# A change to a kernel

A Trainium2 kernel in Tile for eight cores. Each change is traced through the code before it is run; then its result is given, and at the end why.

## The reference

~~~python
import numpy as np
import jax
import jax.numpy as jnp
def _softmax(x, axis=-1):
    return jax.nn.softmax(x, axis=axis)
def _gelu(x):
    return jax.nn.gelu(x, approximate=True)
def _silu(x):
    return jax.nn.silu(x)
def _sigmoid(x):
    return jax.nn.sigmoid(x)
def _layernorm(x, axis=-1, eps=1e-05):
    m = jnp.mean(x, axis=axis, keepdims=True)
    v = jnp.var(x, axis=axis, keepdims=True)
    return (x - m) / jnp.sqrt(v + eps)
def _scatter_add(tgt, idx, src, axis=0):
    return tgt.at[idx].add(src)
def _segment_sum(src, seg, n):
    return jax.ops.segment_sum(src, seg, n)
kernel_name = 'mk_xattn_seq_d1_seqx_r4_17b4b7'
def setup_float32(seed: int=0):
    np.random.seed(seed)
    _w = jnp.asarray
    def _rec_inputs():
        import jax
        import jax.numpy as jnp
        _rk = jax.random.key(0)
        x = -0.000719 + 1.001 * jax.random.normal(jax.random.fold_in(_rk, 1), (8, 512, 320), jnp.float32)
        _lenS = 512 - jax.random.randint(jax.random.fold_in(_rk, 7), (8,), 0, max(1, 512 // 4) + 1, jnp.int32)
        _lenS2 = 512 - jax.random.randint(jax.random.fold_in(_rk, 8), (8,), 0, max(1, 512 // 4) + 1, jnp.int32)
        _ctx_2048P = jax.random.normal(jax.random.fold_in(_rk, 11), (8, 16, 512), jnp.float32)
        _ctx_2048c = jax.random.dirichlet(jax.random.fold_in(_rk, 511), 0.3 * jnp.ones((16,), jnp.float32), (8, 512))
        _ctx_2048t = jnp.einsum('bsk,bkd->bsd', _ctx_2048c, _ctx_2048P)
        _ctx_2048t = _ctx_2048t * jax.lax.rsqrt(jnp.mean(jnp.square(_ctx_2048t)) + 1e-12) * 0.953939
        ctx_2048 = 0.00257118 + 0.99863 * (_ctx_2048t + 0.3 * jax.random.normal(jax.random.fold_in(_rk, 611), (8, 512, 512), jnp.float32))
        fside_S_0 = jax.random.uniform(jax.random.fold_in(_rk, 12), (512,), jnp.float32, 0.0, 0.999706)
        return (x, ctx_2048, fside_S_0)
    x, ctx_2048, fside_S_0 = _rec_inputs()
    def _L0_xattn_setup():
        import jax, jax.numpy as jnp
        import numpy as np
        HEADS = 20
        NUM_TOKENS = 4
        IP_SCALE = 1.0
        SEM_SCALE = 0.5
        RESCALE = 1.0
        EPS = 1e-12
        def _l2norm(x, axis=-1):
            n = jnp.sqrt(jnp.sum(x * x, axis=axis, keepdims=True))
            return x / jnp.maximum(n, EPS)
        key = jax.random.key(0)
        ks = jax.random.split(key, 10)
        B, S, C = (2, 256, 320)
        T, E = (81, 512)
        inp = {'hidden_states': jax.random.normal(ks[0], (B, S, C), jnp.float32), 'encoder_hidden_states': jax.random.normal(ks[1], (B, T, E), jnp.float32), 'spatial_mask': jax.random.uniform(ks[2], (S,), jnp.float32), 'W_q': jax.random.normal(ks[3], (C, C), jnp.float32) * C ** (-0.5), 'W_k': jax.random.normal(ks[4], (E, C), jnp.float32) * E ** (-0.5), 'W_v': jax.random.normal(ks[5], (E, C), jnp.float32) * E ** (-0.5), 'W_k_ip': jax.random.normal(ks[6], (E, C), jnp.float32) * E ** (-0.5), 'W_v_ip': jax.random.normal(ks[7], (E, C), jnp.float32) * E ** (-0.5), 'W_out': jax.random.normal(ks[8], (C, C), jnp.float32) * C ** (-0.5), 'b_out': jnp.zeros((C,), jnp.float32)}
        return inp
    _L0_xattn_all = _L0_xattn_setup()
    _L0_xattn_in = {k: v for k, v in _L0_xattn_all.items() if k in ('W_q', 'W_k', 'W_v', 'W_k_ip', 'W_v_ip', 'W_out', 'b_out')}
    del _L0_xattn_all
    return {'x': x, 'ctx_2048': ctx_2048, 'fside_S_0': fside_S_0, 'L0_xattn_W_q': _L0_xattn_in['W_q'], 'L0_xattn_W_k': _L0_xattn_in['W_k'], 'L0_xattn_W_v': _L0_xattn_in['W_v'], 'L0_xattn_W_k_ip': _L0_xattn_in['W_k_ip'], 'L0_xattn_W_v_ip': _L0_xattn_in['W_v_ip'], 'L0_xattn_W_out': _L0_xattn_in['W_out'], 'L0_xattn_b_out': _L0_xattn_in['b_out']}
def reference_float32(x, ctx_2048, fside_S_0, L0_xattn_W_q, L0_xattn_W_k, L0_xattn_W_v, L0_xattn_W_k_ip, L0_xattn_W_v_ip, L0_xattn_W_out, L0_xattn_b_out):
    import jax
    import jax.numpy as jnp
    def _L0_xattn_ref(hidden_states, encoder_hidden_states, spatial_mask, W_q, W_k, W_v, W_k_ip, W_v_ip, W_out, b_out):
        import jax, jax.numpy as jnp
        import numpy as np
        HEADS = 20
        NUM_TOKENS = 4
        IP_SCALE = 1.0
        SEM_SCALE = 0.5
        RESCALE = 1.0
        EPS = 1e-12
        def _l2norm(x, axis=-1):
            n = jnp.sqrt(jnp.sum(x * x, axis=axis, keepdims=True))
            return x / jnp.maximum(n, EPS)
        B, S, C = hidden_states.shape
        H = HEADS
        Dh = C // H
        attn_scale = Dh ** (-0.5)
        residual = hidden_states
        text_ehs = encoder_hidden_states[:, :-NUM_TOKENS]
        ip_ehs = encoder_hidden_states[:, -NUM_TOKENS:]
        def heads(x):
            return x.reshape(B, -1, H, Dh).transpose(0, 2, 1, 3)
        q = heads(hidden_states @ W_q)
        k_t = heads(text_ehs @ W_k)
        v_t = heads(text_ehs @ W_v)
        scores_t = jnp.einsum('bhsd,bhtd->bhst', q, k_t) * attn_scale
        probs_t = jax.nn.softmax(scores_t, axis=-1)
        text_out = jnp.einsum('bhst,bhtd->bhsd', probs_t, v_t)
        text_out = text_out.transpose(0, 2, 1, 3).reshape(B, S, C)
        k_ip = heads(ip_ehs @ W_k_ip)
        v_ip = heads(ip_ehs @ W_v_ip)
        attn_scores = jnp.einsum('bhsd,bhnd->bhsn', q, k_ip) * attn_scale
        qsem = jnp.einsum('bhst,bte->bhse', probs_t, text_ehs)
        qsem = _l2norm(qsem)
        ip_n = _l2norm(ip_ehs)
        sem = jnp.einsum('bhse,bne->bhsn', qsem, ip_n)
        sem = jax.lax.stop_gradient(sem)
        fused = attn_scores + SEM_SCALE * sem
        probs_ip = jax.nn.softmax(fused, axis=-1)
        probs_ip = probs_ip * spatial_mask[None, None, :, None]
        ip_out = jnp.einsum('bhsn,bhnd->bhsd', probs_ip, v_ip)
        ip_out = ip_out.transpose(0, 2, 1, 3).reshape(B, S, C)
        out = text_out + IP_SCALE * ip_out
        out = out @ W_out + b_out
        out = out + residual
        return out / RESCALE
    x = _L0_xattn_ref(x, ctx_2048, fside_S_0, L0_xattn_W_q, L0_xattn_W_k, L0_xattn_W_v, L0_xattn_W_k_ip, L0_xattn_W_v_ip, L0_xattn_W_out, L0_xattn_b_out)
    return x
_drawn_inputs = setup_float32
def setup_float32(seed=0):
    import zlib
    import numpy as np
    out = dict(_drawn_inputs(seed))
    spreads = {'L0_xattn_b_out': (0.0, 0.1)}
    factors = {}
    for name, (base, spread) in spreads.items():
        noise = np.random.default_rng([zlib.crc32(name.encode()), seed]).standard_normal(out[name].shape)
        drawn = base * np.exp(spread * noise) if base else spread * noise
        out[name] = jnp.asarray(drawn.astype(out[name].dtype))
    for name, factor in factors.items():
        out[name] = (out[name] * factor).astype(out[name].dtype)
    return out
def setup_inputs():
    return {k: jnp.asarray(v).astype(jnp.bfloat16) for k, v in setup_float32(0).items()}
def reference(**inputs):
    out = reference_float32(**{k: v.astype(jnp.float32) for k, v in inputs.items()})
    return jax.tree.map(lambda v: v.astype(jnp.bfloat16), out)
~~~

## The kernel

This version passes the check below.

~~~python
import numpy as np
import ml_dtypes
import concourse.bass as bass
from concourse import mybir
from contextlib import ExitStack
F32 = mybir.dt.float32
BF = mybir.dt.bfloat16
I32 = mybir.dt.int32
ACT = mybir.ActivationFunctionType
ALU = mybir.AluOpType
AX = mybir.AxisListType
ENG = mybir.EngineType
HEADS = [0, 2, 4, 6, 1, 3, 5, 7, 8, 10, 12, 14, 9, 11, 13, 15, 16, 18, 17, 19]
BLK = [0, 0, 1, 1, 2]
TK = [128, 128, 128, 124]
NU = 20
GUARD_STEP = 5
BOUND2 = 120.0 ** 2
def input_shard_spec():
    return {
        "x": (("core_a", "core_b", "hbm"), None, None),
        "ctx_2048": (("core_a", "core_b", "hbm"), None, None),
    }
def _const():
    ident = np.eye(128, dtype=np.float32)
    ind = np.zeros((128, 32), np.float32)
    mq = np.zeros((128, 5, 20), np.float32)
    mv = np.zeros((128, 3, 20), np.float32)
    par = np.zeros((128, 5), np.float32)
    one = np.zeros((128, 5), np.float32)
    for p in range(128):
        ind[p, p // 32] = 1.0
        for blk in range(3):
            c = blk * 128 + (p if blk < 2 else p % 64)
            if blk < 2 or p < 64:
                mv[p, blk, c // 16] = 1
        g, odd = p // 32, (p // 16) % 2
        for quad in range(5):
            want = quad % 2 if quad < 4 else (0 if g < 2 else 1)
            par[p, quad] = 1.0 if odd == want else 0.0
            if odd == want:
                mq[p, quad, HEADS[quad * 4 + g]] = 1
            one[p, quad] = 1.0 if (odd != want and p % 16 == 0) else 0.0
    f = np.concatenate([mq.reshape(128, 100), mv.reshape(128, 60), par, one], 1)
    b = np.concatenate([ident, ind], 1)
    return b.astype(ml_dtypes.bfloat16), f.astype(np.float32)
def kernel(tc, ins, outs):
    nc = tc.nc
    with ExitStack() as st:
        _body(tc, nc, ins, outs[0], st)
def _body(tc, nc, ins, out, st):
    x, ctx, fs = ins["x"], ins["ctx_2048"], ins["fside_S_0"]
    Wq, Wk, Wv = ins["L0_xattn_W_q"], ins["L0_xattn_W_k"], ins["L0_xattn_W_v"]
    Wki, Wvi = ins["L0_xattn_W_k_ip"], ins["L0_xattn_W_v_ip"]
    Wo, bo = ins["L0_xattn_W_out"], ins["L0_xattn_b_out"]
    b_np, f_np = _const()
    b_d = nc.inline_tensor(b_np, name="c_ident")
    f_d = nc.inline_tensor(f_np, name="c_masks")
    PS = bass.MemoryType.PSUM
    pe, dve, act, pool = nc.tensor, nc.vector, nc.scalar, nc.gpsimd
    cst = st.enter_context(tc.tile_pool(name="cst", bufs=1))
    wk = st.enter_context(tc.tile_pool(name="wk", bufs=3))
    fw = st.enter_context(tc.tile_pool(name="fw", bufs=2))
    def ct(shape, dt, name):
        return cst.tile(shape, dt, name=name)
    ctx_sb = ct([128, 4, 512], BF, "ctx_sb")
    x_sb = ct([128, 4, 384], BF, "x_sb")
    wq_sb = ct([128, 3, 384], BF, "wq_sb")
    wk_sb = ct([128, 4, 384], BF, "wk_sb")
    wvg_sb = ct([128, 4, 324], BF, "wvg_sb")
    wki_sb = ct([128, 4, 384], BF, "wki_sb")
    wvi_sb = ct([128, 4, 384], BF, "wvi_sb")
    wf_sb = ct([128, 4, 320], BF, "wf_sb")
    fs_sb = ct([128, 4], BF, "fs_sb")
    cb = ct([128, 160], BF, "cb")
    fm = ct([128, 170], F32, "fm")
    ident, ind = cb[:, 0:128], cb[:, 128:160]
    ctxT = ct([128, 4, 512], BF, "ctxT")
    xT = ct([128, 3, 512], BF, "xT")
    qM = ct([128, 4, 5, 128], BF, "qM")
    kM = ct([128, 5, 512], BF, "kM")
    sq = ct([128, 2, 5, 512], BF, "sq")
    R = ct([128, 20, 128], BF, "R")
    W = ct([128, 5, 128], BF, "W")
    M = ct([128, 4, 512], BF, "M")
    VG = ct([128, 4, 20, 32], BF, "VG")
    E21 = ct([128, 32], BF, "E21")
    ones = ct([128, 128], BF, "ones")
    warm = ct([128, 512], BF, "warm")
    kbd = ct([128, 5, 20, 4], BF, "kbd")
    vbd = ct([128, 3, 20, 4], BF, "vbd")
    ipsq = ct([128, 4, 4], BF, "ipsq")
    ipr = ct([128, 4], F32, "ipr")
    fs32 = ct([128, 4], F32, "fs32")
    gm = ct([128, 8], F32, "gm")
    okb = ct([128, 2], BF, "okb")
    cnt = ct([1, 4], F32, "cnt")
    flag = ct([1, 1], I32, "flag")
    zp = ct([128, 4, 512], BF, "zprev")
    Fs = [ct([128, 512], BF, "F%d" % i) for i in range(2)]
    def r4(w):
        return w.rearrange("(k p) c -> p k c", p=128)
    sy, sc_ = nc.sync, nc.scalar
    sc_.dma_start(cb[:], b_d[:, :])
    sy.dma_start(ctx_sb[:, 0, :], ctx[0, 0:128, :])
    sc_.dma_start(ctx_sb[:, 1, :], ctx[0, 128:256, :])
    sy.dma_start(ctx_sb[:, 2, :], ctx[0, 256:384, :])
    sc_.dma_start(ctx_sb[:, 3, :], ctx[0, 384:512, :])
    pool.dma_start(fm[:], f_d[:, :])
    sy.dma_start(wk_sb[:, :, 0:320], r4(Wk[:, :]))
    sc_.dma_start(x_sb[:, :, 0:320], r4(x[0]))
    sy.dma_start(wq_sb[:, 0:2, 0:320], r4(Wq[0:256, :]))
    sc_.dma_start(wq_sb[0:64, 2, 0:320], Wq[256:320, :])
    sy.dma_start(wvg_sb[:, :, 0:320], r4(Wv[:, :]))
    dve.memset(warm[:], 0.0)
    pool.memset(x_sb[:, :, 320:384], 0.0)
    pool.memset(wq_sb[64:128, 2, 0:320], 0.0)
    pool.memset(ones[:], 1.0)
    pool.memset(E21[:], 0.0)
    pool.memset(E21[:, 21:22], 1.0)
    pool.memset(VG[:], 0.0)
    pool.memset(VG[:, :, :, 16:17], 1.0)
    pool.memset(wf_sb[:, 2:4, :], 0.0)
    pool.memset(W[:], 0.0)
    Wr = W[:].rearrange("p q (g r) -> p q g r", g=4)
    for quad in range(5):
        for want, gs in (((quad % 2, slice(0, 4)),) if quad < 4 else ((0, slice(0, 2)), (1, slice(2, 4)))):
            r = 16 * (1 - want)
            pool.memset(Wr[:, quad, gs, r:r + 1], -1.0)
    pool.memset(zp[:], 0.0)
    for F in Fs:
        pool.memset(F[:, 320:512], 0.0)
        pool.memset(F[:, 464:465], 1.0)
    sy.dma_start(wki_sb[:, :, 0:320], r4(Wki[:, :]))
    sy.dma_start(wvi_sb[:, :, 0:320], r4(Wvi[:, :]))
    sy.dma_start(wf_sb[:, 0:2, :], r4(Wo[0:256, :]))
    sy.dma_start(wf_sb[0:64, 2, :], Wo[256:320, :])
    sy.dma_start(wf_sb[80:81, 3, :], bo[:].rearrange("(o c) -> o c", o=1))
    sy.dma_start(fs_sb[:], fs[:].rearrange("(k p) -> p k", p=128))
    for w in (wk_sb, wq_sb, wki_sb, wvi_sb):
        pool.tensor_copy(w[:, :, 320:384], w[:, :, 256:320])
    act.preload_act_table_set("natural_log_exp_and_others")
    yp = st.enter_context(tc.tile_pool(name="yp", bufs=3, space=PS))
    op = st.enter_context(tc.tile_pool(name="op", bufs=1, space=PS))
    evs = [0]
    def evac(o, i):
        evs[0] += 1
        (dve.tensor_copy if evs[0] % 2 else act.copy)(o, i)
    def kq(blk, tk, tq):
        def lhs(w, kc):
            return w[:, kc, blk * 128:(blk + 1) * 128]
        quads = [q for q in range(5) if BLK[q] == blk]
        for kc in range(4):
            pe.matmul(tk[:], lhs(wk_sb, kc), ctxT[:, kc, :], start=kc == 0, stop=kc == 3)
        for i, q in enumerate(quads):
            p, o = fm[:, 160 + q:161 + q], fm[:, 165 + q:166 + q]
            if i == 0:
                dve.tensor_scalar(kM[:, q, :], tk[:], p, o, ALU.mult, ALU.add)
            else:
                act.activation(kM[:, q, :], tk[:], ACT.Identity, bias=o, scale=p)
        for kc in range(3):
            pe.matmul(tq[:], lhs(wq_sb, kc), xT[:, kc, :], start=kc == 0, stop=kc == 2)
        for i, q in enumerate(quads):
            p = fm[:, 160 + q:161 + q]
            if i == 0:
                dve.tensor_scalar(qM[:, :, q, :], tq[:].rearrange("p (b s) -> p b s", b=4), p, None, ALU.mult)
            else:
                act.mul(qM[:, :, q, :], tq[:].rearrange("p (b s) -> p b s", b=4), p)
        for q in quads:
            pool.tensor_tensor(sq[:, 0, q, :], kM[:, q, :], kM[:, q, :], ALU.mult)
            act.activation(sq[:, 1, q, :].rearrange("p (b s) -> p b s", b=4), qM[:, :, q, :], ACT.Square)
    def ytile(shape, dt=F32):
        return yp.tile(shape, dt, name="y", tag="y")
    def gram(j):
        n = 128 * (j + 1)
        t = ytile([128, 512])
        for ec in range(4):
            pe.matmul(t[:, :n], ctxT[:, ec, j * 128:(j + 1) * 128], ctxT[:, ec, 0:n], start=ec == 0, stop=ec == 3)
        dve.tensor_copy(M[:, j, n - 128:n], t[:, n - 128:n])
        if j:
            act.mul(M[:, j, 0:n - 128], t[:, 0:n - 128], 2.0)
    def ipnorm():
        pool.tensor_tensor(ipsq[:], ctxT[:, :, 508:512], ctxT[:, :, 508:512], ALU.mult)
        pool.tensor_copy(wvg_sb[:, :, 320:324], ctxT[:, :, 508:512])
        t = ytile([128, 4])
        for ec in range(4):
            pe.matmul(t[:], ones[:], ipsq[:, ec, :], start=ec == 0, stop=ec == 3)
        dve.tensor_scalar(ipr[:], t[:], 1e-24, float(2.0 ** 20), ALU.max, ALU.mult)
        act.activation(ipr[:], ipr[:], ACT.Ln)
        act.activation(ipr[:], ipr[:], ACT.Exp, scale=-0.5)
        dve.tensor_scalar(ipr[:], ipr[:], 1024.0, None, ALU.mult)
    def vg(tb):
        t = ytile([128, 324])
        for ec in range(4):
            pe.matmul(t[:], ctxT[:, ec, tb * 128:(tb + 1) * 128], wvg_sb[:, ec, :], start=ec == 0, stop=ec == 3)
        act.copy(VG[:, tb, 0:16, 0:16].rearrange("p (b a g) d -> p b a g d", b=2, a=2),
                 t[:, 0:256].rearrange("p (b g a d) -> p b a g d", b=2, g=4, a=2))
        act.copy(VG[:, tb, 16:20, 0:16].rearrange("p (a g) d -> p a g d", a=2),
                 t[:, 256:320].rearrange("p (g a d) -> p a g d", g=2, a=2))
        dve.tensor_tensor(VG[:, tb, :, 17:21], t[:, 320:324].unsqueeze(1).broadcast_to([128, 20, 4]),
                          ipr[:].unsqueeze(1).broadcast_to([128, 20, 4]), ALU.mult)
    def ipw():
        dve.tensor_copy(fs32[:], fs_sb[:])
        for (w, bd, off) in ((wki_sb, kbd, 0), (wvi_sb, vbd, 100)):
            t = ytile([128, 3, 4])
            for blk in range(3):
                for ec in range(4):
                    pe.matmul(t[:, blk, :], w[:, ec, blk * 128:blk * 128 + 128], ctxT[:, ec, 508:512], start=ec == 0, stop=ec == 3)
            for z, blk in enumerate(BLK if off == 0 else range(3)):
                dve.tensor_tensor(
                    bd[:, z, :, :],
                    fm[:, off + z * 20:off + z * 20 + 20].unsqueeze(2).broadcast_to([128, 20, 4]),
                    t[:, blk, :].unsqueeze(1).broadcast_to([128, 20, 4]), ALU.mult)
        t = ytile([128, 320])
        for kc in range(3):
            pe.matmul(t[0:80, :], vbd[:, kc, :, :].rearrange("p u n -> p (u n)"), wf_sb[:, kc, :], start=kc == 0, stop=kc == 2)
        act.copy(wf_sb[0:80, 3, :], t[0:80, :])
    P, Z = {}, {}
    def scores_at(kq_, qq_, pt):
        S = sp.tile([128, 4, 512], F32, name="S", tag="S")
        for tb in range(4):
            for g in range(4):
                pe.matmul(S[:, g, tb * 128:(tb + 1) * 128], kq_(32 * g, tb), qq_(32 * g),
                          start=True, stop=True, tile_position=(32 * g, 0))
        for hf in range(2):
            act.activation(pt[:, 2 * hf:2 * hf + 2, :, :].rearrange("p g t s -> p g (t s)"),
                           S[:, 2 * hf:2 * hf + 2, :], ACT.Exp, scale=0.25)
    def scores(u):
        sb, quad = divmod(u, 5)
        if u not in P:
            P[u] = wk.tile([128, 4, 4, 128], BF, name="P", tag="P")
        scores_at(lambda r, tb: kM[r:r + 32, quad, tb * 128:(tb + 1) * 128], lambda r: qM[r:r + 32, sb, quad, :], P[u])
    def Y_at(p, z, i):
        y = ytile([128, 512])
        m = TK[i]
        for j in range(i, 4):
            k = TK[j]
            pe.matmul(y[:m, :].rearrange("p (g s) -> p g s", g=4), M[:k, j, i * 128:i * 128 + m], p[:k, :, j, :],
                      start=j == i, stop=j == 3)
        dve.tensor_tensor(z[:m, i, :].rearrange("p (g s) -> p g s", g=4),
                          y[:m, :].rearrange("p (g s) -> p g s", g=4), p[:m, :, i, :], ALU.mult)
    def Y(u, i):
        if u not in Z:
            Z[u] = wk.tile([128, 4, 512], BF, name="Z", tag="Z")
        Y_at(P[u], Z[u], i)
    def outp_at(p, z, v, r):
        o = op.tile([128, 128], F32, name="O", tag="O")
        for j in range(4):
            k = TK[j]
            for g in range(4):
                pe.matmul(o[32 * g:32 * g + 32, :], v(k, j, g), p[:k, g, j, :],
                          start=j == 0, stop=False, tile_position=(0, 32 * g))
        for j in range(4):
            k = TK[j]
            for g in range(4):
                pe.matmul(o[32 * g:32 * g + 32, :], E21[:k, :], z[:k, j, g * 128:(g + 1) * 128],
                          start=False, stop=j == 3, tile_position=(0, 32 * g))
        act.copy(r, o[:])
    def outp(u):
        sb, quad = divmod(u, 5)
        outp_at(P[u], Z[u], lambda k, j, g: VG[:k, j, quad * 4 + g, :], R[:, u, :])
    fin = {}
    def fin0(sb):
        d = fin[sb] = {}
        t = ytile([128, 20, 32], BF)
        for quad in range(5):
            if quad < 4:
                b, a = divmod(quad, 2)
                dst = t[:, b * 8:b * 8 + 8, :].rearrange("p (g a) r -> p a g r", a=2)[:, a]
            else:
                dst = t[:, 16:20, :].rearrange("p (g a) r -> p a g r", a=2)
            pe.transpose(dst, R[:, sb * 5 + quad, :], ident)
        T = d["T"] = fw.tile([128, 20, 32], BF, name="Tt", tag="Tt")
        act.copy(T[:], t[:])
        i = ytile([128, 80])
        for quad in range(5):
            pe.matmul(i[:], qM[:, sb, quad, :], kbd[:, quad, :, :].rearrange("p u n -> p (u n)"),
                      start=quad == 0, stop=quad == 4)
        ips = d["ips"] = fw.tile([128, 80], F32, name="ips", tag="ips")
        act.copy(ips[:], i[:])
    def fin1(sb):
        d = fin[sb]
        e = dve if sb == 3 else pool
        T, F = d["T"], Fs[sb % 2]
        sc = d["sc"] = fw.tile([128, 8, 20], F32, name="sc", tag="sc")
        rden, n2, L, r, w = [sc[:, i, :] for i in range(5)]
        dve.reciprocal(rden, T[:, :, 16])
        e.tensor_tensor(n2, T[:, :, 21], rden, ALU.mult)
        e.tensor_tensor(n2, n2, rden, ALU.mult)
        e.tensor_scalar(n2, n2, 1e-24, float(2.0 ** 20), ALU.max, ALU.mult)
        act.activation(L, n2, ACT.Ln)
        act.activation(r, L, ACT.Exp, scale=-0.5)
        e.tensor_tensor(F[:, 0:320].rearrange("p (u d) -> p u d", u=20), T[:, :, 0:16],
                          rden.unsqueeze(2).broadcast_to([128, 20, 16]), ALU.mult)
    def fin2(sb):
        d = fin[sb]
        e = dve if sb == 3 else pool
        T, ips, sc = d["T"], d["ips"], d["sc"]
        big = d["big"] = fw.tile([128, 3, 20, 4], F32, name="big", tag="big")
        rden, n2, L, r, w, mx, sm, rs = [sc[:, i, :] for i in range(8)]
        sem, f1, ee = big[:, 0], big[:, 1], big[:, 2]
        fl = "p u n -> p (u n)"
        e.tensor_scalar(w, r, 2048.0, None, ALU.mult)
        e.tensor_tensor(w, w, rden, ALU.mult)
        e.tensor_tensor(sem, T[:, :, 17:21], w.unsqueeze(2).broadcast_to([128, 20, 4]), ALU.mult)
        e.tensor_scalar(sem, sem, 2.0, -2.0, ALU.min, ALU.max)
        e.tensor_tensor(f1.rearrange(fl), sem.rearrange(fl), ips[:], ALU.add)
        dve.tensor_reduce(mx, f1, AX.X, ALU.max)
        e.tensor_tensor(f1, f1, mx.unsqueeze(2).broadcast_to([128, 20, 4]), ALU.subtract)
        act.activation(ee, f1, ACT.Exp, scale=0.25)
    def fin3(sb):
        d = fin[sb]
        e = dve if sb == 3 else pool
        sc, ee, F = d["sc"], d["big"][:, 2], Fs[sb % 2]
        sm, rs = sc[:, 6, :], sc[:, 7, :]
        dve.tensor_reduce(sm, ee, AX.X, ALU.add)
        dve.reciprocal(rs, sm)
        e.tensor_scalar(rs, rs, fs32[:, sb:sb + 1], None, ALU.mult)
        e.tensor_tensor(F[:, 384:464].rearrange("p (u n) -> p u n", u=20), ee,
                          rs.unsqueeze(2).broadcast_to([128, 20, 4]), ALU.mult)
    def fin4(sb):
        d = fin[sb]
        F = Fs[sb % 2]
        t = ytile([128, 4, 128], BF)
        for i in range(4):
            pe.transpose(t[:, i, :], F[:, i * 128:(i + 1) * 128], ident)
        FT = d["FT"] = fw.tile([128, 4, 128], BF, name="FT", tag="FT")
        act.copy(FT[:], t[:])
    def fin5(sb):
        FT = fin[sb]["FT"]
        o = ytile([128, 320])
        for i in range(4):
            pe.matmul(o[:], FT[:, i, :], wf_sb[:, i, :], start=i == 0, stop=i == 3)
        mine = fw.tile([128, 320], BF, name="mine", tag="mine")
        dve.tensor_tensor(mine[:], o[:], x_sb[:, sb, 0:320], ALU.add)
        ev = fw.tile([128, 8, 320], BF, name="ev", tag="ev")
        with tc.collective(replica_groups=[list(range(8))], shared_outs=[ev[:]], sems=1) as cc:
            (recv,) = cc.sems
            inc = cc.remote_dma_broadcast_einops(ev[:], mine[:], remote_sem=recv, repeat="R p f -> S p R f")
            cc.wait_inc(recv, inc, acquire=[ev[:]])
        nc.sync.dma_start(out[:, sb * 128:(sb + 1) * 128, :].rearrange("r p c -> p r c"), ev[:])
    def guard_norms(z):
        if True:
            for part in range(2):
                t = ytile([128, 512])
                for g in range(4):
                    pe.matmul(t[32 * g:32 * g + 32, :], ind, sq[:, z, g if part == 0 else 4, :], start=True, stop=True,
                              tile_position=(0, 32 * g))
                dve.tensor_reduce(gm[:, part * 2 + z:part * 2 + z + 1], t[:], AX.X, ALU.max)
    def guard_ok():
        for part in range(2):
            dve.tensor_tensor(gm[:, 4 + part:5 + part], gm[:, 2 * part:2 * part + 1], gm[:, 2 * part + 1:2 * part + 2], ALU.mult)
        dve.tensor_scalar(okb[:], gm[:, 4:6], BOUND2, None, ALU.is_le)
    def guard_flag():
        t = ytile([32, 2])
        pe.matmul(t[:], ones[:, 0:32], okb[:], start=True, stop=True, tile_position=(0, 0))
        dve.tensor_reduce(cnt[:, 0:1], t[0:1, :], AX.X, ALU.add)
        dve.tensor_scalar(flag[:], cnt[:, 0:1], 255.5, None, ALU.is_lt)
    def fallback():
        mx = ct([128, 4], F32, "mx")
        pt = ct([128, 4, 4, 128], BF, "ptmp")
        zt = ct([128, 4, 512], BF, "ztmp")
        k1 = ct([128, 512], BF, "k1")
        q1 = ct([128, 128], BF, "q1")
        w1 = ct([128, 128], BF, "w1")
        v1 = ct([128, 4, 4, 32], BF, "v1")
        r1 = ct([128, 128], BF, "r1")
        g = GUARD_STEP
        fl = "p o s -> p (o s)"
        with tc.For_i(0, 5, 1) as qd:
            dve.tensor_copy(k1[:], kM[:, bass.ds(qd, 1), :].rearrange(fl))
            with tc.For_i(0, 4, 1) as sb:
                cur = qM[:, bass.ds(sb, 1), bass.ds(qd, 1), :].rearrange("p b o s -> p (b o s)")
                dve.tensor_copy(q1[:], cur)
                S = sp.tile([128, 4, 512], F32, name="S", tag="S")
                for r in range(4):
                    pe.matmul(S[:, r, 0:508], q1[32 * r:32 * r + 32, :], k1[32 * r:32 * r + 32, 0:508],
                              start=True, stop=True, tile_position=(32 * r, 0))
                dve.tensor_reduce(mx[:], S[:, :, 0:508], AX.X, ALU.max)
                dve.tensor_tensor(w1[:].rearrange("p (g r) -> p g r", g=4),
                                  W[:, bass.ds(qd, 1), :].rearrange("p o (g r) -> p (o g) r", g=4),
                                  mx[:].unsqueeze(2).broadcast_to([128, 4, 32]), ALU.mult)
                t = ytile([128, 128], BF)
                pe.transpose(t[:], w1[:], ident)
                dve.tensor_tensor(cur, q1[:], t[:], ALU.add)
        with tc.For_i(0, g + 2, 1) as u:
            qd = u % 5
            dve.tensor_copy(k1[:], kM[:, bass.ds(qd, 1), :].rearrange(fl))
            dve.tensor_copy(q1[:], qM[:].rearrange("p b q s -> p (b q) s")[:, bass.ds(u, 1), :].rearrange(fl))
            dve.tensor_copy(v1[:], VG[:, :, bass.ds(qd * 4, 4), :])
            scores_at(lambda r, tb: k1[r:r + 32, tb * 128:(tb + 1) * 128], lambda r: q1[r:r + 32, :], pt)
            for i in range(4):
                Y_at(pt, zt, i)
            outp_at(pt, zt, lambda k, j, g: v1[:k, j, g, :], r1[:])
            dve.tensor_copy(R[:, bass.ds(u, 1), :].rearrange(fl), r1[:])
            dve.tensor_copy(P[g][:], P[g + 1][:])
            dve.tensor_copy(P[g + 1][:], pt[:])
            for i in range(4):
                m = TK[i]
                dve.tensor_copy(Z[g][:m, i, :], zp[:m, i, :])
                dve.tensor_copy(zp[:m, i, :], zt[:m, i, :])
    steps = {u: [[], [], [], []] for u in range(NU + 1)}
    steps[1][0] = [lambda: kq(2, ytile([128, 512]), ytile([128, 512]))]
    steps[1][3] = [ipw]
    steps[2][3] = [lambda: guard_norms(0)]
    steps[3][3] = [lambda: guard_norms(1)]
    steps[4][1] = [guard_ok]
    steps[4][3] = [guard_flag]
    for sb in range(3):
        b = 5 * sb + 6
        steps[b][0].append(lambda sb=sb: fin0(sb))
        steps[b + 1][2].append(lambda sb=sb: fin1(sb))
        steps[b + 2][1].append(lambda sb=sb: fin2(sb))
        steps[b + 3][1].append(lambda sb=sb: fin3(sb))
        steps[b + 4][0].append(lambda sb=sb: fin4(sb))
        steps[b + 4][2].append(lambda sb=sb: fin5(sb))
    def man():
        return tc.manual_schedule(engines={ENG.PE, ENG.Activation, ENG.DVE})
    def step(u):
        if u + 1 < NU:
            scores(u + 1)
        for i in range(3):
            Y(u, i)
            for f in steps[u][i]:
                f()
        Y(u, 3)
        outp(u - 1)
        for f in steps[u][3]:
            f()
    with man():
        with tc.tile_pool(name="pp", bufs=4, space=PS) as pp:
            def ptile(shape, dt):
                return pp.tile(shape, dt, name="pt", tag="pt")
            t = ptile([128, 512], F32)
            for _ in range(8):
                pe.matmul(t[:], warm[:, 0:128], warm[:], start=True, stop=True)
            for tb in range(4):
                t = ptile([128, 4, 128], BF)
                for ec in range(4):
                    pe.transpose(t[:, ec, :], ctx_sb[:, tb, ec * 128:(ec + 1) * 128], ident)
                evac(ctxT[:, :, tb * 128:(tb + 1) * 128], t[:])
            for sb in range(4):
                t = ptile([128, 3, 128], BF)
                for kc in range(3):
                    pe.transpose(t[:, kc, :], x_sb[:, sb, kc * 128:(kc + 1) * 128], ident)
                evac(xT[:, :, sb * 128:(sb + 1) * 128], t[:])
            kq(0, ptile([128, 512], F32), ptile([128, 512], F32))
        sp = st.enter_context(tc.tile_pool(name="sp", bufs=1, space=PS, reuse_waits="tile"))
        gram(3)
        scores(0)
        gram(2)
        gram(1)
        gram(0)
        ipnorm()
        scores(1)
        Y(0, 3)
        Y(0, 2)
        kq(1, ytile([128, 512]), ytile([128, 512]))
        Y(0, 1)
        Y(0, 0)
        for tb in range(4):
            vg(tb)
        for u in range(1, GUARD_STEP):
            step(u)
        fv = nc.values_load(flag[0:1, 0:1], engines=[ENG.PE, ENG.Activation, ENG.DVE, ENG.Pool, ENG.SP])
        step(GUARD_STEP)
    with tc.If(fv != 0, preferred_fallthrough_block=False):
        fallback()
    with man():
        for u in range(GUARD_STEP + 1, NU):
            step(u)
        outp(NU - 1)
        for fl in steps[NU]:
            for f in fl:
                f()
        fin0(3)
        fin1(3)
        fin2(3)
        fin3(3)
        fin4(3)
        fin5(3)
~~~

## The check

Each version is built for the chip and then run in the instruction-level simulator with its race detector on. The run must end, and the outputs must be finite and agree with the reference within bounds. A version can fail by a data race, a semaphore race, a deadlock, NaN or inf, wrong values, a read of memory that it has not written, or a refusal by the build. The simulator fills memory that was never written with NaN and refuses most reads of bytes that still belong to an earlier tile. Tile gives a tile its slot at its first write; tiles of one tag take their slots in the order in which the code first writes them, while other ready work may be reordered; a deadlock over slots is found when the kernel is built.

## Change 1, to the kernel above

~~~diff
--- before.py
+++ after.py
@@ -130,12 +130,12 @@
     pool.memset(zp[:], 0.0)
     for F in Fs:
         pool.memset(F[:, 320:512], 0.0)
-        pool.memset(F[:, 464:465], 1.0)
+        pool.memset(F[:, 448:449], 1.0)
     sy.dma_start(wki_sb[:, :, 0:320], r4(Wki[:, :]))
     sy.dma_start(wvi_sb[:, :, 0:320], r4(Wvi[:, :]))
     sy.dma_start(wf_sb[:, 0:2, :], r4(Wo[0:256, :]))
     sy.dma_start(wf_sb[0:64, 2, :], Wo[256:320, :])
-    sy.dma_start(wf_sb[80:81, 3, :], bo[:].rearrange("(o c) -> o c", o=1))
+    sy.dma_start(wf_sb[64:65, 3, :], bo[:].rearrange("(o c) -> o c", o=1))
     sy.dma_start(fs_sb[:], fs[:].rearrange("(k p) -> p k", p=128))
     for w in (wk_sb, wq_sb, wki_sb, wvi_sb):
         pool.tensor_copy(w[:, :, 320:384], w[:, :, 256:320])
@@ -214,7 +214,8 @@
         t = ytile([128, 320])
         for kc in range(3):
             pe.matmul(t[0:80, :], vbd[:, kc, :, :].rearrange("p u n -> p (u n)"), wf_sb[:, kc, :], start=kc == 0, stop=kc == 2)
-        act.copy(wf_sb[0:80, 3, :], t[0:80, :])
+        act.copy(wf_sb[0:64, 3, :], t[0:64, :])
+        act.copy(wf_sb[64:80, 2, :], t[64:80, :])
     P, Z = {}, {}
     def scores_at(kq_, qq_, pt):
         S = sp.tile([128, 4, 512], F32, name="S", tag="S")
@@ -260,85 +261,159 @@
         sb, quad = divmod(u, 5)
         outp_at(P[u], Z[u], lambda k, j, g: VG[:k, j, quad * 4 + g, :], R[:, u, :])
     fin = {}
-    def fin0(sb):
+    U4 = "p (u n) -> p u n"
+    def bc(a, n):
+        return a.unsqueeze(2).broadcast_to([128, a.shape[1], n])
+    def fin0(sb, nq=5):
         d = fin[sb] = {}
         t = ytile([128, 20, 32], BF)
-        for quad in range(5):
+        for quad in range(nq):
             if quad < 4:
                 b, a = divmod(quad, 2)
                 dst = t[:, b * 8:b * 8 + 8, :].rearrange("p (g a) r -> p a g r", a=2)[:, a]
             else:
                 dst = t[:, 16:20, :].rearrange("p (g a) r -> p a g r", a=2)
             pe.transpose(dst, R[:, sb * 5 + quad, :], ident)
+        n = min(4 * nq, 20)
         T = d["T"] = fw.tile([128, 20, 32], BF, name="Tt", tag="Tt")
-        act.copy(T[:], t[:])
+        act.copy(T[:, 0:n, :], t[:, 0:n, :])
         i = ytile([128, 80])
         for quad in range(5):
             pe.matmul(i[:], qM[:, sb, quad, :], kbd[:, quad, :, :].rearrange("p u n -> p (u n)"),
                       start=quad == 0, stop=quad == 4)
         ips = d["ips"] = fw.tile([128, 80], F32, name="ips", tag="ips")
         act.copy(ips[:], i[:])
+        d["n"] = n
+        d["sc"] = fw.tile([128, 8, 20], F32, name="sc", tag="sc")
+        d["big"] = fw.tile([128, 4, 20, 4], F32, name="big", tag="big")
+    def sl(sb):
+        d = fin[sb]
+        n = d["n"]
+        return d, n, [d["sc"][:, i, 0:n] for i in range(8)], [d["big"][:, i, 0:n, :] for i in range(4)]
     def fin1(sb):
-        d = fin[sb]
-        e = dve if sb == 3 else pool
+        d, n, (rden, n2, r, w, mx, sm, rs, rd2), _ = sl(sb)
         T, F = d["T"], Fs[sb % 2]
-        sc = d["sc"] = fw.tile([128, 8, 20], F32, name="sc", tag="sc")
-        rden, n2, L, r, w = [sc[:, i, :] for i in range(5)]
-        dve.reciprocal(rden, T[:, :, 16])
-        e.tensor_tensor(n2, T[:, :, 21], rden, ALU.mult)
-        e.tensor_tensor(n2, n2, rden, ALU.mult)
-        e.tensor_scalar(n2, n2, 1e-24, float(2.0 ** 20), ALU.max, ALU.mult)
-        act.activation(L, n2, ACT.Ln)
-        act.activation(r, L, ACT.Exp, scale=-0.5)
-        e.tensor_tensor(F[:, 0:320].rearrange("p (u d) -> p u d", u=20), T[:, :, 0:16],
-                          rden.unsqueeze(2).broadcast_to([128, 20, 16]), ALU.mult)
+        dve.reciprocal(rden, T[:, 0:n, 16])
+        pool.tensor_tensor(n2, T[:, 0:n, 21], rden, ALU.mult)
+        pool.tensor_tensor(n2, n2, rden, ALU.mult)
+        pool.tensor_scalar(n2, n2, 1e-24, float(2.0 ** 20), ALU.max, ALU.mult)
+        pool.tensor_tensor(F[:, 0:16 * n].rearrange(U4, u=n), T[:, 0:n, 0:16], bc(rden, 16), ALU.mult)
     def fin2(sb):
-        d = fin[sb]
-        e = dve if sb == 3 else pool
-        T, ips, sc = d["T"], d["ips"], d["sc"]
-        big = d["big"] = fw.tile([128, 3, 20, 4], F32, name="big", tag="big")
-        rden, n2, L, r, w, mx, sm, rs = [sc[:, i, :] for i in range(8)]
-        sem, f1, ee = big[:, 0], big[:, 1], big[:, 2]
-        fl = "p u n -> p (u n)"
-        e.tensor_scalar(w, r, 2048.0, None, ALU.mult)
-        e.tensor_tensor(w, w, rden, ALU.mult)
-        e.tensor_tensor(sem, T[:, :, 17:21], w.unsqueeze(2).broadcast_to([128, 20, 4]), ALU.mult)
-        e.tensor_scalar(sem, sem, 2.0, -2.0, ALU.min, ALU.max)
-        e.tensor_tensor(f1.rearrange(fl), sem.rearrange(fl), ips[:], ALU.add)
+        d, n, (rden, n2, r, w, mx, sm, rs, rd2), (sem, f1, ee, _) = sl(sb)
+        act.activation(r, n2, ACT.Ln)
+        act.activation(r, r, ACT.Exp, scale=-0.5)
+        pool.tensor_tensor(w, r, rden, ALU.mult)
+        pool.tensor_scalar(w, w, 2048.0, None, ALU.mult)
+        pool.tensor_tensor(sem, d["T"][:, 0:n, 17:21], bc(w, 4), ALU.mult)
+        pool.tensor_scalar(sem, sem, 2.0, -2.0, ALU.min, ALU.max)
+        pool.tensor_tensor(f1, sem, d["ips"][:, 0:4 * n].rearrange(U4, u=n), ALU.add)
+    def fin3(sb):
+        d, n, (rden, n2, r, w, mx, sm, rs, rd2), (sem, f1, ee, _) = sl(sb)
         dve.tensor_reduce(mx, f1, AX.X, ALU.max)
-        e.tensor_tensor(f1, f1, mx.unsqueeze(2).broadcast_to([128, 20, 4]), ALU.subtract)
+        pool.tensor_tensor(f1, f1, bc(mx, 4), ALU.subtract)
+    def fin3b(sb):
+        d, n, (rden, n2, r, w, mx, sm, rs, rd2), (sem, f1, ee, _) = sl(sb)
         act.activation(ee, f1, ACT.Exp, scale=0.25)
-    def fin3(sb):
-        d = fin[sb]
-        e = dve if sb == 3 else pool
-        sc, ee, F = d["sc"], d["big"][:, 2], Fs[sb % 2]
-        sm, rs = sc[:, 6, :], sc[:, 7, :]
-        dve.tensor_reduce(sm, ee, AX.X, ALU.add)
-        dve.reciprocal(rs, sm)
-        e.tensor_scalar(rs, rs, fs32[:, sb:sb + 1], None, ALU.mult)
-        e.tensor_tensor(F[:, 384:464].rearrange("p (u n) -> p u n", u=20), ee,
-                          rs.unsqueeze(2).broadcast_to([128, 20, 4]), ALU.mult)
-    def fin4(sb):
-        d = fin[sb]
+    def fin3c(sb):
+        d, n, (rden, n2, r, w, mx, sm, rs, rd2), (sem, f1, ee, pr) = sl(sb)
+        F = Fs[sb % 2]
+        pool.tensor_tensor(pr[:, :, 0:2], ee[:, :, 0:2], ee[:, :, 2:4], ALU.add)
+        pool.tensor_tensor(sm, pr[:, :, 0], pr[:, :, 1], ALU.add)
+        act.activation(rs, sm, ACT.Ln)
+        act.activation(rs, rs, ACT.Exp, scale=-1.0)
+        pool.tensor_scalar(rs, rs, fs32[:, sb:sb + 1], None, ALU.mult)
+        pool.tensor_tensor(F[:, 384:448].rearrange(U4, u=16), ee[:, 0:16, :], bc(rs[:, 0:16], 4), ALU.mult)
+        if n > 16:
+            pool.tensor_tensor(F[:, 320:336].rearrange(U4, u=4), ee[:, 16:20, :], bc(rs[:, 16:20], 4), ALU.mult)
+    def fin4(sb, chunks=(0, 1, 2, 3)):
         F = Fs[sb % 2]
         t = ytile([128, 4, 128], BF)
-        for i in range(4):
-            pe.transpose(t[:, i, :], F[:, i * 128:(i + 1) * 128], ident)
-        FT = d["FT"] = fw.tile([128, 4, 128], BF, name="FT", tag="FT")
-        act.copy(FT[:], t[:])
+        for i, c in enumerate(chunks):
+            pe.transpose(t[:, i, :], F[:, c * 128:(c + 1) * 128], ident)
+        FT = fw.tile([128, 4, 128], BF, name="FT", tag="FT")
+        act.copy(FT[:, 0:len(chunks), :], t[:, 0:len(chunks), :])
+        return FT
+    def outmm(o, FT, chunks, start, stop):
+        for i, c in enumerate(chunks):
+            pe.matmul(o[:], FT[:, i, :], wf_sb[:, c, :], start=start and i == 0, stop=stop and i == len(chunks) - 1)
     def fin5(sb):
-        FT = fin[sb]["FT"]
         o = ytile([128, 320])
-        for i in range(4):
-            pe.matmul(o[:], FT[:, i, :], wf_sb[:, i, :], start=i == 0, stop=i == 3)
+        outmm(o, fin[sb]["FT"], range(4), True, True)
         mine = fw.tile([128, 320], BF, name="mine", tag="mine")
         dve.tensor_tensor(mine[:], o[:], x_sb[:, sb, 0:320], ALU.add)
+        send(sb, mine)
+    def send(sb, mine):
         ev = fw.tile([128, 8, 320], BF, name="ev", tag="ev")
         with tc.collective(replica_groups=[list(range(8))], shared_outs=[ev[:]], sems=1) as cc:
             (recv,) = cc.sems
             inc = cc.remote_dma_broadcast_einops(ev[:], mine[:], remote_sem=recv, repeat="R p f -> S p R f")
             cc.wait_inc(recv, inc, acquire=[ev[:]])
         nc.sync.dma_start(out[:, sb * 128:(sb + 1) * 128, :].rearrange("r p c -> p r c"), ev[:])
+    def last():
+        u = NU - 1
+        F = Fs[1]
+        fin[2]["FT"] = fin4(2)
+        outp(u - 1)
+        Y(u, 3)
+        fin0(3, 4)
+        Y(u, 2)
+        fin5(2)
+        fin1(3)
+        Y(u, 1)
+        fin2(3)
+        t4 = ytile([128, 4, 32])
+        hd = [0, 2, 1, 3]
+        for g in range(4):
+            for j in range(4):
+                k = TK[j]
+                pe.matmul(t4[:, hd[g], 0:21], P[u][:k, g, j, :], VG[:k, j, 16 + g, 0:21], start=j == 0, stop=j == 3)
+        tz = op.tile([128, 4], F32, name="O", tag="O")
+        def zr(j):
+            k = TK[j]
+            for g in range(4):
+                pe.matmul(tz[:, hd[g]:hd[g] + 1], Z[u][:k, j, g * 128:(g + 1) * 128], ones[:k, 0:1],
+                          start=j == 3 and g == 0, stop=j == 0 and g == 3)
+        zr(3)
+        zr(2)
+        Y(u, 0)
+        l = fw.tile([128, 8, 4], F32, name="l", tag="l")
+        lb = fw.tile([128, 4, 4, 4], F32, name="lb", tag="lb")
+        rden, rd2, n2, r, mx, sm, rs = [l[:, i, :] for i in range(7)]
+        g2, sem, f1, ee = [lb[:, i] for i in range(4)]
+        dve.reciprocal(rden, t4[:, :, 16])
+        dve.tensor_tensor(rd2, rden, rden, ALU.mult)
+        dve.scalar_tensor_tensor(g2, t4[:, :, 17:21], 2048.0, bc(rden, 4), ALU.mult, ALU.mult)
+        dve.tensor_tensor(F[:, 256:320].rearrange(U4, u=4), t4[:, :, 0:16], bc(rden, 16), ALU.mult)
+        fin3(3)
+        zr(1)
+        zr(0)
+        dve.tensor_tensor(n2, tz[:], rd2, ALU.mult)
+        dve.tensor_scalar(n2, n2, 1e-24, float(2.0 ** 20), ALU.max, ALU.mult)
+        act.activation(r, n2, ACT.Ln)
+        act.activation(r, r, ACT.Exp, scale=-0.5)
+        dve.tensor_tensor(sem, g2, bc(r, 4), ALU.mult)
+        dve.tensor_scalar(sem, sem, 2.0, -2.0, ALU.min, ALU.max)
+        dve.tensor_tensor(f1, sem, fin[3]["ips"][:, 64:80].rearrange(U4, u=4), ALU.add)
+        dve.tensor_reduce(mx, f1, AX.X, ALU.max)
+        dve.tensor_tensor(f1, f1, bc(mx, 4), ALU.subtract)
+        fin3b(3)
+        fin3c(3)
+        act.activation(ee, f1, ACT.Exp, scale=0.25)
+        dve.tensor_reduce(sm, ee, AX.X, ALU.add)
+        dve.reciprocal(rs, sm)
+        dve.scalar_tensor_tensor(F[:, 320:336].rearrange(U4, u=4), ee, fs32[:, 3:4], bc(rs, 4), ALU.mult, ALU.mult)
+        o = ytile([128, 320])
+        FT = fin4(3, (0, 1, 3))
+        outmm(o, FT, (0, 1, 3), True, False)
+        for kc in range(3):
+            w = 128 if kc < 2 else 64
+            pe.matmul(o[:, kc * 128:kc * 128 + w], xT[:, kc, 384:512], ident[:, 0:w], start=False, stop=False)
+        FT = fin4(3, (2,))
+        outmm(o, FT, (2,), False, True)
+        mine = fw.tile([128, 320], BF, name="mine", tag="mine")
+        dve.tensor_copy(mine[:, 0:176], o[:, 0:176])
+        act.copy(mine[:, 176:320], o[:, 176:320])
+        send(3, mine)
     def guard_norms(z):
         if True:
             for part in range(2):
@@ -408,12 +483,9 @@
     steps[4][3] = [guard_flag]
     for sb in range(3):
         b = 5 * sb + 6
-        steps[b][0].append(lambda sb=sb: fin0(sb))
-        steps[b + 1][2].append(lambda sb=sb: fin1(sb))
-        steps[b + 2][1].append(lambda sb=sb: fin2(sb))
-        steps[b + 3][1].append(lambda sb=sb: fin3(sb))
-        steps[b + 4][0].append(lambda sb=sb: fin4(sb))
-        steps[b + 4][2].append(lambda sb=sb: fin5(sb))
+        for ph, sl_, f in ((0, 0, fin0), (0, 2, fin1), (1, 0, fin2), (1, 3, fin3), (2, 1, fin3b), (2, 2, fin3c),
+                           (3, 0, lambda sb: fin[sb].__setitem__("FT", fin4(sb))), (3, 2, fin5)):
+            steps[b + ph][sl_].append(lambda sb=sb, f=f: f(sb))
     def man():
         return tc.manual_schedule(engines={ENG.PE, ENG.Activation, ENG.DVE})
     def step(u):
@@ -462,20 +534,11 @@
             vg(tb)
         for u in range(1, GUARD_STEP):
             step(u)
-        fv = nc.values_load(flag[0:1, 0:1], engines=[ENG.PE, ENG.Activation, ENG.DVE, ENG.Pool, ENG.SP])
         step(GUARD_STEP)
+    fv = nc.values_load(flag[0:1, 0:1], engines=[ENG.PE, ENG.Activation, ENG.DVE, ENG.Pool, ENG.SP])
     with tc.If(fv != 0, preferred_fallthrough_block=False):
         fallback()
     with man():
-        for u in range(GUARD_STEP + 1, NU):
+        for u in range(GUARD_STEP + 1, NU - 1):
             step(u)
-        outp(NU - 1)
-        for fl in steps[NU]:
-            for f in fl:
-                f()
-        fin0(3)
-        fin1(3)
-        fin2(3)
-        fin3(3)
-        fin4(3)
-        fin5(3)
+        last()
~~~

### Trace

1. Hunks in order.
   - The ones column of both F tiles moves from 464 to 448, and the bias row of `wf_sb` chunk 3 moves from 80 to 64.
   - `ipw` splits its copy into `wf_sb[0:64, 3]` and `wf_sb[64:80, 2]`.
   - The fin stages are recut: `sc` and `big` are created in fin0, `big` grows to 4 planes, and fin3b/fin3c, `outmm`, `send` and `last` are new, with new fw tags `l` and `lb`.
   - The steps table is rewritten, `values_load` moves out of the manual block, and the tail becomes `last()`.

2. Do the F columns and `wf_sb` rows agree? Chunk 3 is F columns 384..511. `F[:, 384:448]` holds heads 0..15 by 4, which is rows 0..63, and column 448 is row 64, the bias. Chunk 2 is columns 256..383. Column 320 is row 64, so `F[:, 320:336]` meets rows 64..79, which come from `t[64:80, :]`, i.e. heads 16..19. Columns 336:384 and 449:512 keep the zero memset, and the matching `wf_sb` rows are zero from `memset(wf_sb[:, 2:4, :], 0.0)`. The mapping agrees.

3. Does the ipw matmul see the new rows of chunk 2? It reads `wf_sb[:, 2, :]` before the copies. Rows 64..127 are then zero, and `vbd` there is zero because `mv` is set only under `blk < 2 or p < 64`. The copy is a tracked write after that read. Operand starts 0 and 64 match in PSUM and SBUF.

4. fin0 with nq=4: quads 0..3 fill head slots 0..15 of `t` (b=0,1; a=0,1). `act.copy(T[:, 0:n, :], t[:, 0:n, :])` with n=16 reads only those, so the unwritten slots 16..19 stay unread. Every later T read uses `0:n`. `ips` is full, 80 columns. R 15..18 are needed; R[18] comes from `outp(u - 1)` with u=19, earlier in `last`.

5. Names in `sl`: eight `sc` slices map to rden, n2, r, w, mx, sm, rs, rd2 in every stage. fin1 writes rden and n2; fin2 writes r, w, sem, f1; fin3 writes mx; fin3b writes ee; fin3c writes pr[0:2], sm, rs. Each is written before its read. exp(-ln(sm)) is a reciprocal, and sm is at least 1 since the maximum was subtracted. Pool operands are all SBUF, as the Trainium skill's PSUM page requires of GpSimd.

6. Steps table for sb=0: fin0 6, fin1 6, fin2 7, fin3 7, fin3b 8, fin3c 8, fin4 9, fin5 9. For sb=2: 16, 16, 17, 17, 18, 18, 19, 19. The loop runs u=6..18, so the two entries of step 19 do not run there; `last` supplies `fin4(2)` and `fin5(2)`. `f=f` binds each stage. fin0 at step 5sb+6 needs R[5sb+4], written by outp in step 5sb+5. Step 18 issues scores(19), so P[19] exists.

7. `t4`: `ytile([128, 4, 32])` in F32 is 512 bytes, one bank. For each g the four j run to completion before the next g starts. A later start clears bits of the bank but not data, as the PSUM page states, so finished groups survive. Columns 0:21 are written and only 0:21 are read. VG 16..19 hold heads 16, 18, 17, 19 (`"p (g a d) -> p a g d"`), and `hd = [0, 2, 1, 3]` puts them in natural order, matching `ips[:, 64:80]`.

8. `tz`: can the single start corrupt columns? The start is at j=3, g=0 on column 0; it clears the bank's bits. g=1, 2, 3 go to columns 2, 1, 3 with clear bits and overwrite; zr(2), zr(1), zr(0) find the bits set and add. That is the idiom the PSUM page permits: disjoint columns, first_mm only on the first. All 128 partitions are written. zr(3), zr(2) follow Y(u,3), Y(u,2); zr(1), zr(0) follow Y(u,1), Y(u,0), and only `:k` rows are read. The O slot is free after the act copy of outp(18).

9. Arithmetic in `last`: g2 = 2048·g·rden, n2 = tz·rden²·2^20, r = 1/(1024·norm), so sem = 2·cosine, and the exp scale 0.25 makes it 0.5·cosine plus 0.25·ips. This equals the reference. `scalar_tensor_tensor` and `tensor_tensor` there have one PSUM input each, the other in SBUF. fs32 column 3 is used for sb=3.

10. Final accumulation: `outmm(o, FT, (0, 1, 3), True, False)` starts on the whole [128,320]. The residual matmuls add `xT[:, kc, 384:512]` transposed by ident into columns 0:128, 128:256, 256:320, all with bits set. Chunk 2 comes last. F 0:256 is from fin1 (16·16), 256:320 and 320:336 from `last`, 384:448 from fin3c. No chunk is stale or missing.

11. DVE and ACT both read `o`: columns 0:176 and 176:320 lie in one bank, and the PSUM page counts read against read as a collision. Bank-level dependency tracking serialises two engines on the same bank of a tensor, so the two copies are ordered.

12. Slots of tag y (3) in `last`, by first write: fin4(2), Y3, fin0 t, ips, Y2, o, Y1, t4, Y0, fin4 t, o, fin4 t. `o` is first written after the transposes of the first fin4(3). Even in strict rotation the second `o` follows t4, whose four DVE reads precede fin3(3) and depend only on PE work up to and including Y0. The last t follows Y0. FT's third tile needs FT(2), read by fin5(2) long before.

13. Cycle across manual orders? DVE at fin3(3) waits for Pool f1, which needs ACT's Ln/Exp of fin2(3), earlier in ACT order than anything waiting on that DVE point. ACT's Ln for n2 waits for DVE n2, which waits for zr(0), which needs only DVE's Y0 product. fin3b waits for Pool's subtract after the mx already issued. PE's fin4(3) waits for F 0:256 and 384:448 from Pool, which never waits on later PE work. The graph is acyclic.

14. `values_load` after step(5): flag is written in step 4, and the load still precedes `tc.If`. Fallback state (P[5], P[6], Z[5], R) is as expected, since step 5 calls scores(6) and fin0(0) is in step 6. `send` keeps the former collective lines and order.

15. Weighing: no fault was found. The riskiest new access is the one-start accumulation in `tz`, closed by `start=j == 3 and g == 0` with disjoint columns; next is the split read of `o`, closed by bank tracking. Remaining doubt lies in builder checks on the changed matmul flags and in the moved flag load. The forecast is that the version passes.

Verdict before the run: it passes the check (chance of passing: 86 in 100).

### Result

The version passed the check.

## Why change 1 passed

A near version gave wrong values:

~~~text
AssertionError: relative error 5.021722e-01 > 2e-2
assert 0.5021722108741318 < 0.02
~~~

From that version to this one:

~~~diff
--- before.py
+++ after.py
@@ -353,8 +353,10 @@
         u = NU - 1
         F = Fs[1]
+        fin[2]["FT"] = fin4(2)
         outp(u - 1)
         Y(u, 3)
         fin0(3, 4)
         Y(u, 2)
+        fin5(2)
         fin1(3)
         Y(u, 1)
~~~

The easiest place to break was the end of the schedule, and the rule that decides it is in the code. The table puts `fin4` and `fin5` at `ph` 3. For sb=2, `b = 5 * sb + 6` is 16, so both land in `steps[19]`. The loop `for u in range(GUARD_STEP + 1, NU - 1)` ends at 18, and `step(19)` is never called. In the passing version `fin[2]["FT"] = fin4(2)` and `fin5(2)` in `last` do that work, so `send(2, mine)` runs.

The near version lacks exactly these two lines. Tokens 256 to 383 of every batch, 128 of 512, are then never projected or broadcast, and no DMA writes them to `out`. A missing quarter that counts as zeros gives a relative error near the square root of 1/4, which is 0.5. The message says 5.021722e-01, so this is the likely reading. What those bytes of `out` held is not printed, though the message reports no NaN.

The other new accesses hold. In `tz`, `start=j == 3 and g == 0` clears the bank's bits once, and four disjoint columns then accumulate, as the Trainium skill's PSUM page allows.

The trace in hindsight. The forecast was right. Step 6 decided it: the two entries of step 19 do not run in the loop, and `last` supplies them.

Step 12 is false in "four DVE reads": `t4` has three, the `reciprocal`, the write of `g2` and the write of `F[:, 256:320]`; `rd2` reads only `rden`.

Step 9 is false in "one PSUM input each": only `g2`, `F[:, 256:320]` and `n2` have one, while `rd2`, `sem`, `f1`, `ee`'s product into `F[:, 320:336]` have none. No instruction there has two, so its conclusion stands.

Step 15 ranked `tz` as the riskiest place rather than the dropped step 19. The result settles its doubts about the matmul flags and the moved `values_load` for the check; the chip was not run.

To carry over. When a loop's last trip is replaced by a hand-written tail, list every callback the table assigns to that trip and find each one's call in the tail.
